# A change to a kernel

A Trainium2 kernel in Tile for eight cores. Each change is traced through the code before it is run; then its result is given, and at the end why.

## The inputs

From the reference program:

~~~python
kernel_name = 'mk_seq_postln_d1_jaxref_r8_1ad984'
~~~

The reference program's inputs, by name, type and shape, before any split over the cores:

~~~text
L0_attn_x: bfloat16 [8, 512, 256]
L0_attn_Wq: bfloat16 [256, 256]
L0_attn_Wk: bfloat16 [64, 256]
L0_attn_Wv: bfloat16 [64, 256]
L0_attn_Wo: bfloat16 [256, 256]
L0_ffn_w_gate: bfloat16 [256, 1024]
L0_ffn_w_up: bfloat16 [256, 1024]
L0_ffn_w_down: bfloat16 [1024, 256]
~~~

## The kernel

This version passes the check below.

~~~python
import numpy as np
import ml_dtypes
import concourse.bass as bass
import concourse.tile as tile
from concourse import mybir
BF = mybir.dt.bfloat16
F32 = mybir.dt.float32
A = mybir.AluOpType
F = mybir.ActivationFunctionType
SCALE = 8.0 ** -0.5
EPS = 1e-5
S, D, H, G = 512, 256, 32, 8
SETS = [(0, 0), (0, 1), (0, 2), (1, 0), (1, 1), (1, 2), (2, 0), (2, 1)]
BLOCKS = [(0, 128), (128, 128), (256, 128), (384, 128)]
def input_shard_spec():
    return {"L0_attn_x": (("core_a", "core_b", "hbm"), None, None)}
def _consts():
    ident = np.eye(128, dtype=np.float32)
    pq = np.zeros((128, 256), np.float32)
    for i in range(3):
        for r in range(4):
            for d in range(8):
                rho, col = 32 * i + 8 * r + d, 32 * r + 8 * i + d
                pq[rho, col] = 1.0
                e, sgn = (d - 4, 1.0) if d >= 4 else (d + 4, -1.0)
                pq[32 * i + 8 * r + e, 128 + col] = sgn
    pkv = np.zeros((128, 192), np.float32)
    for g in range(G):
        for d in range(8):
            c = 8 * g + d
            pkv[c, c] = 1.0
            e, sgn = (d - 4, 1.0) if d >= 4 else (d + 4, -1.0)
            pkv[8 * g + e, 64 + c] = sgn
            pkv[64 + c, 128 + c] = 1.0
    sel = np.zeros((128, 8, 128), np.float32)
    ones = np.zeros((128, 24), np.float32)
    par_of = (np.arange(128) // 32) % 2
    ones[:, 16] = par_of == 0
    ones[:, 17] = par_of == 1
    for s, (t, i) in enumerate(SETS):
        for r in range(4):
            for d in range(8):
                sel[8 * s + d, s, 32 * r + 8 * i + d] = 1.0
                sel[64 + 8 * s + d, s, 32 * r + 8 * i + d] = 1.0
            ones[32 * r + 24 + i, 2 * s + r % 2] = 1.0
            ones[32 * r + 27 + i, 2 * s + r % 2] = 1.0
    inv = 1.0 / 10000.0 ** (np.arange(0, 8, 2, dtype=np.float32) / 8)
    fr = np.einsum("i,j->ij", np.arange(S, dtype=np.float32), inv.astype(np.float32))
    emb = np.concatenate([fr, fr], -1)
    cos = np.tile(np.cos(emb).T, (16, 1))
    sin = np.tile(np.sin(emb).T, (16, 1))
    kcs = np.concatenate([cos[:64], sin[64:]], 0)
    return ident, pq, pkv, ones, cos, sin, kcs, sel
def kernel(tc, ins, outs):
    nc = tc.nc
    out = outs[0]
    x = ins["L0_attn_x"]
    ident, pq, pkv, ones, cos, sin, kcs, sel = _consts()
    bf = ml_dtypes.bfloat16
    cat = lambda *ps: np.ascontiguousarray(np.concatenate(ps, 1))
    c_a = nc.inline_tensor(cat(ident, pkv).astype(bf), name="c_a")
    c_b = nc.inline_tensor(cat(kcs).astype(bf), name="c_b")
    c_c = nc.inline_tensor(cat(pq, cos[:, :128], sin[:, :128], sel[:, 0, :]).astype(bf), name="c_c")
    c_d = nc.inline_tensor(cat(cos[:, 128:], sin[:, 128:]).astype(bf), name="c_d")
    c_e = nc.inline_tensor(np.ascontiguousarray(sel[:, 1:].reshape(128, 896)).astype(bf), name="c_e")
    c_f = nc.inline_tensor(np.ascontiguousarray(ones), name="c_f")
    import contextlib
    with contextlib.ExitStack() as es:
        cp = es.enter_context(tc.tile_pool(name="const", bufs=1))
        wp = es.enter_context(tc.tile_pool(name="work", bufs=2))
        pp = es.enter_context(tc.tile_pool(name="probs", bufs=4))
        psS = es.enter_context(tc.tile_pool(name="psS", bufs=2, space=bass.MemoryType.PSUM))
        psM = es.enter_context(tc.tile_pool(name="psM", bufs=4, space=bass.MemoryType.PSUM))
        es.enter_context(tc.manual_schedule(engines={mybir.EngineType.PE, mybir.EngineType.Activation, mybir.EngineType.DVE, mybir.EngineType.Pool}))
        ca = cp.tile([128, 320], BF, name="ca")
        kcst = cp.tile([128, S], BF, name="kcst")
        cc_ = cp.tile([128, 640], BF, name="cc_")
        trig = cp.tile([128, 2, 384], BF, name="trig")
        selt = cp.tile([128, 7, 128], BF, name="selt")
        onesf = cp.tile([128, 24], F32, name="onesf")
        xs = cp.tile([128, 4, D], BF, name="xs")
        wq = cp.tile([96, 3, D], BF, name="wq")
        wkv = cp.tile([128, D], BF, name="wkv")
        wo = cp.tile([128, 2, D], BF, name="wo")
        wg = cp.tile([128, 2, 1024], BF, name="wg")
        wu = cp.tile([128, 2, 1024], BF, name="wu")
        wd = cp.tile([128, 2, 4, D], BF, name="wd")
        xv = x[0, :, :].rearrange("(t p) d -> p t d", p=128)
        nc.scalar.dma_start(out=ca[:], in_=c_a[:, :])
        nc.sync.dma_start(out=wkv[:64, :], in_=ins["L0_attn_Wk"][:, :])
        nc.sync.dma_start(out=wkv[64:, :], in_=ins["L0_attn_Wv"][:, :])
        nc.scalar.dma_start(out=xs[:, 0:2, :], in_=xv[:, 0:2, :])
        nc.sync.dma_start(out=xs[:, 2:4, :], in_=xv[:, 2:4, :])
        nc.scalar.dma_start(out=kcst[:], in_=c_b[:, :])
        nc.sync.dma_start(out=wq[:, 0:2, :], in_=ins["L0_attn_Wq"][0:192, :].rearrange("(t p) d -> p t d", p=96))
        nc.sync.dma_start(out=cc_[:], in_=c_c[:, :])
        nc.sync.dma_start(out=onesf[:], in_=c_f[:, :])
        nc.sync.dma_start(out=wq[:64, 2, :], in_=ins["L0_attn_Wq"][192:256, :])
        nc.sync.dma_start(out=selt[:], in_=c_e[:, :].rearrange("p (a s) -> p a s", a=7))
        nc.sync.dma_start(out=trig[:], in_=c_d[:, :].rearrange("p (a s) -> p a s", a=2))
        nc.sync.dma_start(out=wo[:], in_=ins["L0_attn_Wo"][:, :].rearrange("(t p) d -> p t d", p=128))
        nc.sync.dma_start(out=wg[:], in_=ins["L0_ffn_w_gate"][:, :].rearrange("(t p) i -> p t i", p=128))
        nc.sync.dma_start(out=wu[:], in_=ins["L0_ffn_w_up"][:, :].rearrange("(t p) i -> p t i", p=128))
        nc.sync.dma_start(out=wd[:], in_=ins["L0_ffn_w_down"][:, :].rearrange("(h j r) n -> j h r n", h=2, r=4))
        idt = ca[:, 0:128]
        pkvt = ca[:, 128:320]
        pqt = cc_[:, 0:256]
        trig0 = cc_[:, 256:512].rearrange("p (a s) -> p a s", a=2)
        sel0 = cc_[:, 512:640]
        zero = cp.tile([128, 512], BF, name="zero")
        nc.vector.memset(zero[:], 0.0)
        mhalf = cp.tile([128, 1], F32, name="mhalf")
        nc.gpsimd.memset(mhalf[:], -0.5)
        id2 = cp.tile([128, 128], BF, name="id2")
        nc.gpsimd.tensor_scalar(id2[:], idt, 2.0, None, op0=A.mult)
        xT = cp.tile([128, 2, S], BF, name="xT")
        wqT = cp.tile([128, 3, 2, 256], BF, name="wqT")
        wkvT = cp.tile([128, 2, 192], BF, name="wkvT")
        woT = cp.tile([128, 2, D], BF, name="woT")
        QT = cp.tile([128, 3, S], BF, name="QT")
        KR = cp.tile([128, S], BF, name="KR")
        KF = cp.tile([128, 8, S], BF, name="KF")
        KP = [[cp.tile([128, S], BF, name="KP%d_%d" % (i, j)) for j in range(2)] for i in range(8)]
        V = cp.tile([128, 4, G, 9], BF, name="V")
        nc.gpsimd.memset(V[:, :, :, 8:9], 1.0)
        work = [0.0]
        def mm(o_, l_, r_, start, stop):
            nc.tensor.matmul(o_, l_, r_, start=start, stop=stop)
            n = 1
            for k in r_.shape[1:]:
                n *= k
            work[0] += n * l_.shape[0] / 128.0
        def tr(o_, i_, id_):
            nc.tensor.transpose(o_, i_, id_)
            work[0] += i_.shape[1] * i_.shape[0] / 128.0
        def warm(dst, n):
            nc.tensor.matmul(dst, zero[:, 0:128], zero[:, 0:n], start=True, stop=True)
            work[0] += n
        du = psM.tile([128, 512], F32, name="du", tag="om")
        for _ in range(6):
            warm(du[:], 512)
        pkw = psM.tile([128, 2, 192], F32, name="pkw", tag="om")
        for kt in range(2):
            mm(pkw[:, kt, :], wkv[:, kt * 128:(kt + 1) * 128], pkvt, True, True)
        nc.vector.tensor_copy(wkvT[:], pkw[:])
        pt = [psM.tile([128, 2, 256], BF, name="ptx", tag="om") for _ in range(2)]
        for hf in range(2):
            for tt in range(2):
                for kt in range(2):
                    tr(pt[hf][:, kt, tt * 128:(tt + 1) * 128], xs[:, 2 * hf + tt, kt * 128:(kt + 1) * 128], idt)
        nc.vector.tensor_copy(xT[:, :, 0:256], pt[0][:])
        nc.scalar.copy(xT[:, :, 256:512], pt[1][:])
        scA = psS.tile([128, 1024], F32, name="sc")
        scB = psS.tile([128, 1024], F32, name="sc")
        def wq_t(t, dst):
            n = 96 if t < 2 else 64
            for kt in range(2):
                mm(dst[:, kt * 256:(kt + 1) * 256], wq[:n, t, kt * 128:(kt + 1) * 128], pqt[:n, :], True, True)
        def q_mm(t, c0, cn, da, dr):
            for o_, lo in ((da, 0), (dr, 128)):
                for kt in range(2):
                    mm(o_, wqT[:, t, kt, lo:lo + 128], xT[:, kt, c0:c0 + cn], kt == 0, kt == 1)
        def q_rope(dst, pa, pr, shape, cos_, sin_):
            ta = wp.tile([128, 384], BF, name="ta")
            tb = wp.tile([128, 384], BF, name="tb")
            n = 1
            for k in shape:
                n *= k
            va, vb = ta[:, 0:n], tb[:, 0:n]
            if len(shape) == 2:
                va, vb = (v.rearrange("p (t q) -> p t q", t=shape[0]) for v in (va, vb))
            nc.vector.tensor_tensor(va, pa, cos_, op=A.mult)
            nc.vector.tensor_tensor(vb, pr, sin_, op=A.mult)
            nc.vector.tensor_tensor(dst, va, vb, op=A.add)
        pka = psM.tile([128, 512], F32, name="pka", tag="om")
        for hf in range(2):
            for kt in range(2):
                mm(pka[:, hf * 256:(hf + 1) * 256], wkvT[:, kt, 0:128], xT[:, kt, hf * 256:(hf + 1) * 256], kt == 0, kt == 1)
        for hf in range(2):
            cs = slice(hf * 256, (hf + 1) * 256)
            nc.vector.tensor_tensor(KR[:, cs], pka[:, cs], kcst[:, cs], op=A.mult)
        wq_t(0, scA[:, 0:512])
        nc.scalar.copy(wqT[:, 0].rearrange("p k c -> p (k c)"), scA[:, 0:512])
        wq_t(1, scA[:, 512:1024])
        nc.scalar.copy(wqT[:, 1].rearrange("p k c -> p (k c)"), scA[:, 512:1024])
        pk = psM.tile([128, 512], F32, name="pk", tag="om")
        mm(pk[:], sel0, KR[:], True, True)
        q_mm(0, 0, 128, scB[:, 0:128], scB[:, 128:256])
        wq_t(2, scB[:, 512:1024])
        nc.scalar.activation(KP[0][0][:], pk[:], F.Identity, scale=onesf[:, 16:17], bias=onesf[:, 0:1])
        q_rope(QT[:, 0, 0:128], scB[:, 0:128], scB[:, 128:256], (128,), trig0[:, 0, :], trig0[:, 1, :])
        nc.scalar.copy(wqT[:, 2].rearrange("p k c -> p (k c)"), scB[:, 512:1024])
        nc.vector.tensor_scalar(KP[0][1][:], pk[:], onesf[:, 17:18], onesf[:, 1:2], op0=A.mult, op1=A.add)
        def setup_rest():
            def kp_set(s, tag, engs):
                pk = psM.tile([128, 512], F32, name="pk", tag="om")
                mm(pk[:], selt[:, s - 1, :], KR[:], True, True)
                nc.vector.tensor_copy(KF[:, s, :], pk[:])
                for par in range(2):
                    engs[par].tensor_scalar(KP[s][par][:], KF[:, s, :], onesf[:, 16 + par:17 + par], onesf[:, 2 * s + par:2 * s + par + 1], op0=A.mult, op1=A.add)
            kp_set(1, "u", (nc.vector, nc.vector))
            pv = psM.tile([128, 4, 64], F32, name="pv", tag="om")
            for kt in range(4):
                for k2 in range(2):
                    mm(pv[:, kt, :], xT[:, k2, kt * 128:(kt + 1) * 128], wkvT[:, k2, 128:192], k2 == 0, k2 == 1)
            nc.vector.tensor_copy(V[:, :, :, 0:8], pv[:].rearrange("p k (g d) -> p k g d", g=G))
            yield
            kp_set(2, "om", (nc.vector, nc.gpsimd))
            yield
            kp_set(3, "om", (nc.gpsimd, nc.gpsimd))
            yield
            pa = psM.tile([128, 2, 128], F32, name="pa", tag="om")
            pr = psM.tile([128, 2, 128], F32, name="pr", tag="om")
            for t in (1, 2):
                q_mm(t, 0, 128, pa[:, t - 1, :], pr[:, t - 1, :])
            q_rope(QT[:, 1:3, 0:128], pa[:], pr[:], (2, 128), *(trig0[:, k:k + 1, :].to_broadcast([128, 2, 128]) for k in range(2)))
            yield
            tag = ["g", "u"]
            for step in (4, 5, "q0", 6, "q1", 7, "q2"):
                if isinstance(step, int):
                    kp_set(step, "om", (nc.gpsimd, nc.gpsimd))
                else:
                    t = int(step[1])
                    pa = psM.tile([128, 384], F32, name="pa", tag="om")
                    pr = psM.tile([128, 384], F32, name="pr", tag="om")
                    for o_, lo in ((pa, 0), (pr, 128)):
                        for kt in range(2):
                            mm(o_[:], wqT[:, t, kt, lo:lo + 128], xT[:, kt, 128:512], kt == 0, kt == 1)
                        if lo == 0:
                            yield
                    q_rope(QT[:, t, 128:512], pa[:], pr[:], (384,), trig[:, 0, :], trig[:, 1, :])
                yield
            pt = psM.tile([128, 2, D], BF, name="pto", tag="om")
            for kt in range(2):
                for ot in range(2):
                    tr(pt[:, kt, ot * 128:(ot + 1) * 128], wo[:, ot, kt * 128:(kt + 1) * 128], idt)
            nc.vector.tensor_copy(woT[:], pt[:])
        def scores_exp(b0, bn, heads, pad):
            nh = len(heads)
            sc = psS.tile([128, 1024], F32, name="sc")
            scv = sc[:].rearrange("p (h k q) -> p h k q", h=nh, k=4)
            half = nh // 2
            if pad > 0:
                warm(sc[:, 0:pad], pad)
            for kt in range(4):
                for j in range(half):
                    for jj in (j, j + half):
                        s, r = divmod(heads[jj], 4)
                        p = 64 * (r // 2)
                        mm(scv[:, jj, kt, :], KP[s][r % 2][p:p + 64, kt * 128:(kt + 1) * 128],
                           QT[p:p + 64, SETS[s][0], b0:b0 + bn], True, True)
            pr = pp.tile([128, 1024], BF, name="pr")
            nc.scalar.activation(pr[:], sc[:], F.Exp, scale=SCALE)
            return pr[:].rearrange("p (h k q) -> p h k q", h=nh, k=4)
        def av(o, pr, heads, bn):
            for j, h in enumerate(heads):
                for kt in range(4):
                    mm(o[:bn, h, :], pr[:, j, kt, :], V[:, kt, h // 4, :], kt == 0, kt == 3)
        def layernorm(dst, y, bn, eps):
            st = wp.tile([128, 6], F32, name="st")
            mv = wp.tile([128, 2], F32, name="mv")
            ve = wp.tile([128, 1], F32, name="ve")
            rs = wp.tile([128, 1], F32, name="rs")
            nc.vector.bn_stats(st[:bn, :], y)
            nc.vector.bn_aggr(mv[:bn, :], st[:bn, :])
            nc.vector.tensor_scalar(ve[:bn, :], mv[:bn, 1:2], eps, None, op0=A.add)
            nc.gpsimd.tensor_tensor(rs[:bn, :], ve[:bn, :], mhalf[:bn, :], op=A.pow)
            nc.vector.tensor_scalar(dst, y, mv[:bn, 0:1], rs[:bn, :], op0=A.subtract, op1=A.mult)
        ffn_done = [0]
        def post(bi, o):
            b0, bn = BLOCKS[bi]
            last = bi == len(BLOCKS) - 1
            def gap(n=1):
                for _ in range(n):
                    yield
            rd = wp.tile([128, H], F32, name="rd")
            on = wp.tile([128, H, 8], BF, name="on")
            nc.vector.reciprocal(rd[:bn, :], o[:bn, :, 8])
            nc.vector.tensor_tensor(on[:bn], o[:bn, :, 0:8], rd[:bn, :].unsqueeze(2).to_broadcast([bn, H, 8]), op=A.mult)
            yield from gap(3)
            onf = on[:].rearrange("p h d -> p (h d)")
            pt = psM.tile([128, 2, 128], BF, name="pt2", tag="om")
            for kt in range(2):
                tr(pt[:, kt, :bn], onf[:bn, kt * 128:(kt + 1) * 128], idt[:bn, :bn])
            oT = wp.tile([128, 2, 128], BF, name="oT")
            nc.vector.tensor_copy(oT[:, :, :bn], pt[:, :, :bn])
            yield from gap()
            pw = psM.tile([128, D], F32, name="pwo", tag="om")
            for kt in range(2):
                mm(pw[:bn, kt * 128:(kt + 1) * 128], xT[:, kt, b0:b0 + bn], idt, kt == 0, False)
            for kt in range(2):
                mm(pw[:bn, :], oT[:, kt, :bn], woT[:, kt, :], False, kt == 1)
            x1 = wp.tile([128, D], BF, name="x1", bufs=3)
            layernorm(x1[:bn, :], pw[:bn, :], bn, EPS)
            yield from gap(3)
            pt = psM.tile([128, 2, 128], BF, name="pt3", tag="om")
            for kt in range(2):
                tr(pt[:, kt, :bn], x1[:bn, kt * 128:(kt + 1) * 128], idt[:bn, :bn])
            x1T = wp.tile([128, 2, 128], BF, name="x1T")
            nc.vector.tensor_copy(x1T[:, :, :bn], pt[:, :, :bn])
            yield from gap()
            hs = []
            def up_half(pool_tile, w, hf, r0):
                for r in (r0, r0 + 1):
                    for kt in range(2):
                        mm(pool_tile[:, r, :bn], w[:, kt, bass.ds(hf * 512 + r, 128, step=4)], x1T[:, kt, :bn], kt == 0, kt == 1)
            while ffn_done[0] < bi:
                yield
            for hf in range(2):
                pg = psM.tile([128, 4, 128], F32, name="pg", tag="om")
                up_half(pg, wg, hf, 0)
                yield from gap()
                up_half(pg, wg, hf, 2)
                yield from gap()
                th = wp.tile([128, 4, 128], F32, name="th")
                nc.scalar.activation(th[:, :, :bn], pg[:, :, :bn], F.Tanh, scale=0.5)
                pu = psM.tile([128, 4, 128], F32, name="pu", tag="om")
                up_half(pu, wu, hf, 0)
                yield from gap()
                up_half(pu, wu, hf, 2)
                g1 = wp.tile([128, 4, 128], F32, name="g1")
                h = wp.tile([128, 4, 128], F32, name="h")
                nc.vector.scalar_tensor_tensor(g1[:, :, :bn], th[:, :, :bn], 1.0, pg[:, :, :bn], op0=A.add, op1=A.mult)
                nc.vector.tensor_tensor(h[:, :, :bn], g1[:, :, :bn], pu[:, :, :bn], op=A.mult)
                a = wp.tile([128, 4, 128], F32, name="a")
                nc.vector.tensor_scalar(a[:, :, :bn].bitcast(mybir.dt.int32), h[:, :, :bn].bitcast(mybir.dt.int32), 0x7FFFFFFF, None, op0=A.bitwise_and)
                mx = wp.tile([128, 2, 128], F32, name="mx")
                mn = wp.tile([128, 2, 128], F32, name="mn")
                av_ = a[:].rearrange("p (u v) q -> p u v q", v=2)
                nc.vector.tensor_tensor(mx[:, :, :bn], av_[:, :, 0, :bn], av_[:, :, 1, :bn], op=A.max)
                nc.vector.tensor_tensor(mn[:, :, :bn], av_[:, :, 0, :bn], av_[:, :, 1, :bn], op=A.min)
                lo = wp.tile([128, 128], F32, name="lo")
                hi = wp.tile([128, 128], F32, name="hi")
                th2 = wp.tile([128, 128], F32, name="th2")
                nc.vector.tensor_tensor(lo[:, :bn], mx[:, 0, :bn], mx[:, 1, :bn], op=A.min)
                nc.vector.tensor_tensor(hi[:, :bn], mn[:, 0, :bn], mn[:, 1, :bn], op=A.max)
                nc.vector.tensor_tensor(th2[:, :bn], lo[:, :bn], hi[:, :bn], op=A.max)
                mk = wp.tile([128, 4, 128], BF, name="mk")
                nc.vector.tensor_tensor(mk[:, :, :bn], a[:, :, :bn], th2[:, :bn].unsqueeze(1).to_broadcast([128, 4, bn]), op=A.is_ge)
                hh = wp.tile([128, 4, 128], BF, name="hh", tag="hh", bufs=3)
                nc.gpsimd.tensor_tensor(hh[:, :, :bn], mk[:, :, :bn], h[:, :, :bn], op=A.mult)
                hs.append(hh)
            yield from gap(2)
            pd = psM.tile([128, D], F32, name="pd", tag="om")
            for kt in range(2):
                mm(pd[:bn, kt * 128:(kt + 1) * 128], x1T[:, kt, :bn], id2[:], kt == 0, False)
            for hf in range(2):
                for r in range(4):
                    mm(pd[:bn, :], hs[hf][:, r, :bn], wd[:, hf, r, :], False, hf == 1 and r == 3)
                if hf == 0:
                    yield from gap(4)
            ffn_done[0] += 1
            ob = wp.tile([128, D], BF, name="ob", tag="ob%d" % bi, bufs=1)
            every = cp.tile([128, 8, D], BF, name="every%d" % bi)
            layernorm(ob[:bn, :], pd[:bn, :], bn, 4 * EPS)
            with tc.collective(replica_groups=[list(range(8))], shared_outs=[every[:]], sems=1) as cc:
                (recv,) = cc.sems
                cc.remote_dma_broadcast_einops(every[:], ob[:], remote_sem=recv, repeat="R p f -> S p R f")
                cc.wait_inc(recv, 16, acquire=[every[:]])
            nc.sync.dma_start(out=out[:, b0:b0 + bn, :].rearrange("r p f -> p r f"), in_=every[:bn])
            yield
        chunks = []
        for bi, (b0, bn) in enumerate(BLOCKS):
            if bn == 128:
                hl = [[4 * s + par, 4 * s + par + 2] for s in range(8) for par in range(2)]
            else:
                hl = [[4 * s + r for r in range(4)] for s in range(8)]
            for heads in hl:
                chunks.append((bi, b0, bn, heads, heads is hl[-1]))
        LAG = 2
        os_, prs = {}, {}
        active = [setup_rest()]
        def advance():
            for g in reversed(list(active)):
                if next(g, "end") == "end":
                    active.remove(g)
        def do_av(c):
            bi, b0, bn, heads, last = chunks[c]
            if bi not in os_:
                os_[bi] = psM.tile([128, H, 9], F32, name="o", tag="om")
            av(os_[bi], prs.pop(c), heads, bn)
            if last:
                active.append(post(bi, os_[bi]))
        for c, (bi, b0, bn, heads, last) in enumerate(chunks):
            pad = 0 if c == 0 else int(min(512, max(0, 950 - work[0])))
            work[0] = -pad
            prs[c] = scores_exp(b0, bn, heads, pad)
            if c >= LAG:
                do_av(c - LAG)
            advance()
        for c in range(len(chunks) - LAG, len(chunks)):
            do_av(c)
        while active:
            advance()
~~~

## The check

Each version is built for the chip and then run in the instruction-level simulator with its race detector on. The run must end, and the outputs must be finite and agree with the reference within bounds. A version can fail by a data race, a semaphore race, a deadlock, NaN or inf, wrong values, a read of memory that it has not written, or a refusal by the build. The simulator fills memory that was never written with NaN and refuses most reads of bytes that still belong to an earlier tile. Tile gives a tile its slot at its first write; tiles of one tag take their slots in the order in which the code first writes them, while other ready work may be reordered; a deadlock over slots is found when the kernel is built.

## Change 1, to the kernel above

~~~diff
--- before.py
+++ after.py
@@ -11,7 +11,7 @@
 EPS = 1e-5
 S, D, H, G = 512, 256, 32, 8
 SETS = [(0, 0), (0, 1), (0, 2), (1, 0), (1, 1), (1, 2), (2, 0), (2, 1)]
-BLOCKS = [(0, 128), (128, 128), (256, 128), (384, 128)]
+BLOCKS = [(0, 128), (128, 128), (256, 128), (384, 64), (448, 64)]
 def input_shard_spec():
     return {"L0_attn_x": (("core_a", "core_b", "hbm"), None, None)}
 def _consts():
@@ -350,8 +350,8 @@
                 if hf == 0:
                     yield from gap(4)
             ffn_done[0] += 1
-            ob = wp.tile([128, D], BF, name="ob", tag="ob%d" % bi, bufs=1)
-            every = cp.tile([128, 8, D], BF, name="every%d" % bi)
+            ob = wp.tile([bn, D], BF, name="ob", tag="ob%d" % bi, bufs=1)
+            every = cp.tile([bn, 8, D], BF, name="every%d" % bi)
             layernorm(ob[:bn, :], pd[:bn, :], bn, 4 * EPS)
             with tc.collective(replica_groups=[list(range(8))], shared_outs=[every[:]], sems=1) as cc:
                 (recv,) = cc.sems
~~~

### Trace

1. Hunk one replaces the last `BLOCKS` entry (384, 128) with (384, 64) and (448, 64). This touches the `chunks` list, `scv` views of `psS` tiles, the `o`, `pt2`, `pw`, `pt3`, `pg`, `pu`, `pd` tiles of tag `om`, and every `:bn` slice in `post`. Hunk two shapes `ob` and `every` as `[bn, …]`; there are now five of each name, `every0` to `every4`, and five collectives.

2. Chunk counts. Blocks 0 to 2 still give 16 chunks each (c = 0–47). Blocks 3 and 4 take the `else` list, 8 chunks of 4 heads: c = 48–55 and 56–63. The total stays 64, and `heads is hl[-1]` marks c = 55 and c = 63. Output rows 384–447 and 448–511 cover the sequence exactly.

3. Score banks. With bn = 64, nh = 4 and `half` = 2, the view is 4·4·64 = 1024, the whole tile. Heads 0 and 1 fill columns 0–511 (bank 0), heads 2 and 3 fill 512–1023 (bank 1). Do two row tiles meet in one bank? `p = 64 * (r // 2)` puts r = 0, 1 on rows 0–63 and r = 2, 3 on rows 64–127. The pair `(j, j + half)` is therefore row tile 0 into bank 0 and row tile 64 into bank 1. The Trainium skill's PSUM page names different row tiles in one bank as the collision; this layout keeps them apart.

4. Attention and projections. `mm(o[:bn, h, :], pr[:, j, kt, :], …)` has a [128, 64] stationary and writes 64 partitions; j runs over 4 heads and matches `scv`. Each head's four matmuls finish before the next head's `start`, so bits cleared over the bank do not break an open group. In `pw`, kt = 0 starts and clears bank × quadrants 0–1; kt = 1 finds clear bits in columns 128–255 and overwrites; the rest accumulate on the same 64 partitions. `pd` follows the same pattern.

5. Transposes at bn = 64: `onf[:64, …]` with `idt[:64, :64]` writes `pt[:, kt, :64]`, an even, aligned bf16 run. Copies read only `:bn`, so columns 64–127 of `oT` and `x1T` stay unwritten; are they read? `oT[:, kt, :bn]`, `x1T[:, kt, :bn]`, `hs[hf][:, r, :bn]` and all FFN operands stop at 64.

6. Closer overlap of posts is new, so slots need tracing. A post has segments: 0 (`on`), 3 (`pt2`), 4 (`pw`), 7 (`x1T`), 8–14 (FFN), 16 (`pd` start), 20 (finish). post2 starts at round 49, post3 at 57 after `do_av(55)`, post4 at 64.
   post2 passes its guard at 57, since post1 finished at 53, and finishes at 69. post3 waits in `while ffn_done[0] < bi` from 65 and enters FFN at 70; post4 enters at 83. Each wait is a trace-time yield that an older generator ends.

7. Tag `om`, 4 slots. The worst point is c = 60: post2 holds `pg` and `pu` (its segment 10 ran at 59), `o` of block 4 has been live since c = 58, and post3, advanced first by `reversed`, writes `pt2`. That is four, exactly the slots. `pt2` is copied out in the same segment; post2's segment 11 then reads `pg` and `pu` before writing the next `pg`. At c = 61 `pw` meets `pg` and `o`: three. FFN stages never overlap because of the guard. Code order never needs a fifth slot.

8. Work slots. `x1T` has two: post2's lives in rounds 56–65 (last read by the `id2` matmuls), post3's 64–78, post4's from 71. At 64 two are live; at 71 post2's is gone. `on` lives three rounds, with posts at least seven apart. `hh` has 3 slots and FFNs are serial. `x1` has 3 and is read by segment 7.

9. Collective tiles. `layernorm(ob[:bn, :], …)` writes all 64 rows of a 64-row `ob`, so `ob[:]` sends no unwritten rows. `every[:]` is [64, 8, 256], matching "S p R f", and `every[:bn]` is the whole tile. Each has its own name, so no buffer is reused across collectives. Growth is about 4.5 KiB per partition, small. `wait_inc(recv, 16, …)` does not depend on bn in the printed lines; how the collective allots a fifth semaphore is not printed.

10. Weighing: no certain fault was found. The riskiest new access is `pt2` of post3 taking the fourth `om` slot at c = 60, closed by `nc.vector.tensor_copy(oT[:, :, :bn], pt[:, :, :bn])` in the same segment. The residual doubt is the 64-partition broadcast and the fifth collective. The forecast is a pass.

Verdict before the run: it passes the check (chance of passing: 82 in 100).

### Result

The version passed the check.

## Why change 1 passed

A near version read memory that it had not written, or went out of bounds:

~~~text
concourse.bass_interp.WorkerFailure: Worker process crashed during simulation: 1 (exit code 1), 2 (exit code 1), 3 (exit code 1), 4 (exit code 1), 5 (exit code 1), 6 (exit code 1), 7 (exit code 1), 8 (exit code 1)
Worker 1 raised RuntimeError: Attempt to read data for sbuf tensor ob_2382 (id: 271) accessed memory that's partially uninitialized
(The other workers' errors are in this exception's `raised`, and on stderr.)
~~~

From that version to this one:

~~~diff
--- before.py
+++ after.py
@@ -351,6 +351,6 @@
                     yield from gap(4)
             ffn_done[0] += 1
-            ob = wp.tile([128, D], BF, name="ob", tag="ob%d" % bi, bufs=1)
-            every = cp.tile([128, 8, D], BF, name="every%d" % bi)
+            ob = wp.tile([bn, D], BF, name="ob", tag="ob%d" % bi, bufs=1)
+            every = cp.tile([bn, 8, D], BF, name="every%d" % bi)
             layernorm(ob[:bn, :], pd[:bn, :], bn, 4 * EPS)
             with tc.collective(replica_groups=[list(range(8))], shared_outs=[every[:]], sems=1) as cc:
~~~

The easiest place to break was the broadcast source. With the two new 64-row blocks, `layernorm(ob[:bn, :], pd[:bn, :], bn, 4 * EPS)` writes rows 0–63, while `cc.remote_dma_broadcast_einops(every[:], ob[:], ...)` sends the whole tile. `ob = wp.tile([bn, D], ...)` makes those two extents equal.

The near version kept `[128, D]`, so rows 64–127 of that `ob` had no writer. Its message, "sbuf tensor ob_2382 ... partially uninitialized", names that tensor; the reader is the sending broadcast, since a broadcast with `repeat=` is a push from its sender's own source and no other printed line reads `ob`. The two tile lines are the whole difference between the versions. `every` shrinks too, so destination and source both have 64 partitions, and `every[:bn]` reads exactly what arrives.

The rule comes from the check's text and the message: a push broadcast whose source has rows never written is refused, even where nothing later uses those rows.

The other risk is the `om` tag. At c = 60 post2's `pg` and `pu`, block 4's `o` and post3's `pt2` fill all four slots. `nc.vector.tensor_copy(oT[:, :, :bn], pt[:, :, :bn])` stands before post2's next `pg` in code order.

On a chip. No chip run of this version is shown, and a pass in the simulator leaves that open.

The trace in hindsight. The forecast was right. Step 9 decided it: `ob[:]` is 64 rows and all are written. Recounted and standing: 64 chunks, post starts at 49, 57 and 64, FFN entries at 57, 70 and 83, four `om` slots at c = 60, 4.5 KiB of growth. The result settles, for the simulator, the two doubts left in step 10: the 64-partition broadcast and the fifth collective, whose semaphore allotment rested on unprinted code. The pass also shows that the build found no deadlock over the slots of step 7. Step 10 ranked `pt2` as the riskiest access, while the near run failed at the source tile that step 9 had closed.

To carry over. When a block size drops below the tile height, compare each whole-tile read, a collective's source above all, with the rows its writer now covers, then recount PSUM slots where the shorter blocks make pipeline stages overlap.
